# A change to a kernel

A Trainium2 kernel in raw Bass. Each change is traced through the code before it is run; then its result is given, and at the end why.

## The inputs

From the reference program:

~~~python
kernel_name = 'mk_decoder_preln_d1_seqx_r4_7b4e37'
~~~

The reference program's inputs, by name, type and shape:

~~~text
x: float32 [2, 512, 1024]
ctx_4096: float32 [2, 1024, 1024]
L0_attn_Wq: float32 [1024, 4096]
L0_attn_Wk: float32 [1024, 1024]
L0_attn_Wv: float32 [1024, 1024]
L0_attn_Wo: float32 [4096, 1024]
L0_xattn_x1_scale: float32 [1]
L0_xattn_x1_zp: float32 [1]
L0_xattn_x2_scale: float32 [1]
L0_xattn_x2_zp: float32 [1]
L0_ffn_A_w: float32 [512, 1024]
L0_ffn_B_w: float32 [1024, 512]
L0_ffn_Wq_w: float32 [16, 1024]
L0_ffn_keys: float32 [64, 16]
~~~

## The kernel

This version passes the check below. Parts that the changes do not touch are left out, as marked.

~~~python
from contextlib import ExitStack
import numpy as np
import concourse.bass as bass
from concourse import mybir
BACC = {"dynamic_dma_scratch_size": 2048}
P = 128
ALU = mybir.AluOpType
ACT = mybir.ActivationFunctionType
AX = mybir.AxisListType
F32 = mybir.dt.float32
F32R = mybir.dt.float32r
BF16 = mybir.dt.bfloat16
# ... lines 13 to 17 left out
EXPERTS, RANK, TOP_K, ROUTER = 64, 8, 16, 16
# ... lines 19 to 26 left out
PLACE = dict(zip(BODY, [2, 0, 1, 2, 0, 1, 0, 2, 1, 0]))
PIECES = 28
# ... lines 29 to 37 left out
def build(nc, x, ctx_in, Wq, Wk, Wv, Wo, x1s, x1z, x2s, x2z, A_w, B_w, Wr, keys, cos_in, sin_in, out,
          stages=3):
    NB, S, D = x.shape
    KT = D // P
    TT = NB * S // P
    TPB = TT // NB
    H = S
    x_t = x.rearrange("b (t p) d -> (b t) p d", p=P)
    out_t = out.rearrange("b (t p) d -> (b t) p d", p=P)
    def hold(es):
        def sb(name, shape, dt):
            return es.enter_context(nc.sbuf_tensor(name, shape, dt))
        def ps(name, shape, dt):
            return es.enter_context(nc.psum_tensor(name, shape, dt))
        def sem(name):
            return es.enter_context(nc.semaphore(name))
        return sb, ps, sem
    with ExitStack() as whole:
        sb, _, _ = hold(whole)
# ... lines 57 to 69 left out
        with ExitStack() as first:
            xn = [first.enter_context(nc.sbuf_tensor(f"xn_{n}", [P, KT, TT * P], F32R)) for n in ("hi", "lo")]
        NR = EXPERTS * RANK
        a_rows = sb("a_rows", [P, NR // P, D], F32)
        b_rows = sb("b_rows", [P, D // P, NR], F32)
        q2 = sb("q2", [P, NB * KT, D], BF16)
        banks = whole.enter_context(nc.psum_tensor("banks", [P, 8, 512], F32))
        q2_dram = nc.dram_tensor("q2_dram", [NB * D, D], BF16, kind="Internal").ap()
        shared = (resid, ident, identb, stats, moments, rstd, lnw, mean_rstd, scal, calc, scl, one, raw,
                  a_rows, b_rows, q2, banks, KT, TT, TPB, H)
# ... lines 80 to 89 left out
        _, _, sem = hold(es)
# ... lines 91 to 97 left out
class Links:
    def __init__(self, eng, s):
        self.eng, self.s, self.n = eng, s, 0
    def __call__(self, ins):
        self.n += 1
        ins.then_inc(self.s, 1)
# ... lines 104 to 108 left out
def quant_constants(nc, scal, calc, D, link):
# ... lines 110 to 115 left out
    link(nc.vector.tensor_tensor(S12, S1, S2, ALU.mult))
    nc.vector.tensor_tensor(T0, Z1M, S12, ALU.mult)
    link(nc.vector.tensor_tensor(T1, Z2M, S12, ALU.mult))
    nc.vector.tensor_scalar(COL, T0, -1.0, None, ALU.mult)
    nc.vector.tensor_scalar(ROW, T1, -1.0, None, ALU.mult)
    link(nc.vector.tensor_tensor(BOTH, T0, Z2M, ALU.mult))
    link(nc.vector.tensor_scalar(BOTH, BOTH, float(D), None, ALU.mult))
def row_scale_in(nc, moments, lnw, ts, var_ready):
    nc.vector.tensor_scalar(lnw[:, 0, ts], moments[:, ts, 1], EPS, None, ALU.add).then_inc(var_ready, 1)
def row_scale_out(nc, lnw, rstd, ts, link):
    link(nc.vector.reciprocal(lnw[:, 2, ts], lnw[:, 1, ts]))
    link(nc.vector.tensor_tensor(lnw[:, 3, ts], lnw[:, 0, ts], lnw[:, 2, ts], ALU.mult))
    link(nc.vector.tensor_tensor(lnw[:, 2, ts], lnw[:, 3, ts], lnw[:, 1, ts], ALU.add))
    link(nc.vector.tensor_scalar(lnw[:, 3, ts], lnw[:, 2, ts], 0.5, None, ALU.mult))
    link(nc.vector.reciprocal(rstd[:, ts], lnw[:, 3, ts]))
def attention(nc, held, es, x_t, Wq, Wk, Wv, Wo, cos_in, sin_in, quant_in, ctx_rows, q2_rows, A_w, B_w, xn,
              resid, ident, identb, stats, moments, rstd, lnw, mean_rstd, scal, calc, scl, one, raw,
              a_rows, b_rows, q2, banks, KT, TT, TPB, H):
    sb, psum, sem = held
    SCALE = float(HEAD) ** -0.5
    D = KT * P
    kT = [sb(f"kT_{n}", [P, 2, H], F32R) for n in ("hi", "lo")]
    vv = [sb(f"v_{n}", [P, 2, TPB, HEAD], F32R) for n in ("hi", "lo")]
    qo = [sb(f"qo_{n}", [P, HPG + 1, 2, H], F32R) for n in ("hi", "lo")]
    ring = [sb(f"ring_{n}", [P, 3, D], F32R) for n in ("hi", "lo")]
    prob = sb("prob", [P, 1280], F32)
    pT = [sb(f"pT_{n}", [P, 1280], F32R) for n in ("hi", "lo")]
# ... lines 143 to 151 left out
    score = banks[:, 0:3, :]
    turned = banks[:, 3:5, :]
    mixed = banks[:, 5, :]
    bank = [banks[:, 6, :], banks[:, 7, :]]
# ... lines 156 to 203 left out
    def source(g, name):
        if name[0] in "QKV":
# ... lines 206 to 208 left out
            return (w[:, bass.ds(head * HEAD, HEAD)].rearrange("(k p) c -> p k c", p=P), KT)
        half, pair = "AB".index(name[0]), int(name[1])
        return (Wo[bass.ds((g * HPG + 2 * pair) * HEAD, 2 * HEAD), half * 512:half * 512 + 512]
# ... lines 212 to 214 left out
    def _(sp):
# ... lines 216 to 226 left out
        for n, v in enumerate(quant_in):
            sp.dma_start(scal[:, n:n + 1], v.rearrange("(a b) -> a b", a=1).to_broadcast([P, 1])).then_inc(scal_in, 16)
# ... lines 229 to 240 left out
        for b in range(TT // TPB):
            if b == 1:
                sp.wait_ge(c_stored, 16 * 2 * GROUPS)
            else:
                sp.wait_ge(c_stored, 16 * KT)
            sp.dma_start(q2[:, b * KT:(b + 1) * KT, :],
# ... lines 247 to 249 left out
    def _(pool):
# ... lines 251 to 260 left out
        def split(n, name, slot):
            pool.wait_ge(block_hi, n + 1)
            nc.gpsimd.tensor_tensor(ring[1][:, PLACE[name], :], raw[:, slot, :],
                                    as32(ring[0][:, PLACE[name], :]), ALU.subtract).then_inc(block_lo, 1)
# ... lines 265 to 316 left out
    def _(act):
# ... lines 318 to 328 left out
        def ln_high(t):
            for n in (2 * t, 2 * t + 1):
                k0 = 4 * (n % 2)
                act.wait_ge(ln_turned, n + 1)
                nc.scalar.copy(xn[0][:, k0:k0 + 4, t * P:(t + 1) * P], ln_bank(score, turned, n)).then_inc(ln_hi, 1)
        def split(n, name, slot, uses, free):
# ... lines 335 to 339 left out
            nc.scalar.copy(ring[0][:, PLACE[name], :], raw[:, slot, :]).then_inc(block_hi, 1)
        def rope_high(n, dst):
            act.wait_ge(rope_sum, n + 1)
            nc.scalar.copy(dst, rope[:, 0, :]).then_inc(rope_hi, 1)
        def v_high(n, b):
            act.wait_ge(v_turned, n + 1)
            nc.scalar.copy(vv[0][:, b, :, :], turned[:, b, :].rearrange("p (j c) -> p j c", c=HEAD)).then_inc(v_hi, 1)
        def body(g, last):
# ... lines 348 to 358 left out
            def probs_high(u):
                for c in range(3):
# ... lines 361 to 363 left out
                    nc.scalar.copy(pT[0][:, CHUNKS[c][0]:CHUNKS[c][0] + CHUNK_WIDTH[c]],
# ... lines 365 to 371 left out
            def out_high(u):
                act.wait_ge(mix_done, ub + (u + 1))
                nc.scalar.copy(qo[0][:, o_place(u // 2), u % 2, :], mixed[:]).then_inc(o_hi, 1)
# ... lines 375 to 460 left out
    def _(dve):
        link = Links(dve, dve_link)
        def ln_low(n):
            t, k0 = n // 2, 4 * (n % 2)
            dve.wait_ge(ln_hi, n + 1)
            nc.vector.tensor_tensor(xn[1][:, k0:k0 + 4, t * P:(t + 1) * P], ln_bank(score, turned, n),
                                    as32(xn[0][:, k0:k0 + 4, t * P:(t + 1) * P]), ALU.subtract).then_inc(ln_lo, 1)
        def ln_rows(h):
# ... lines 469 to 471 left out
            nc.vector.scalar_tensor_tensor(mean_rstd[:, ts], moments[:, ts, 0], -1.0, rstd[:, ts],
                                           ALU.mult, ALU.mult).then_inc(scaled_mean, 1)
# ... lines 474 to 476 left out
        def ln_scale(t):
# ... lines 478 to 480 left out
            nc.vector.tensor_scalar(stage(t), resid[:, t, :], rstd[:, t:t + 1], mean_rstd[:, t:t + 1],
                                    ALU.mult, ALU.add).then_inc(ln_out_v, 1)
# ... lines 483 to 496 left out
        def rope_products(m, n):
            b = bank[m[1]]
# ... lines 499 to 501 left out
            nc.vector.tensor_tensor(rope[:, 0, :], b[:], cos[:], ALU.mult)
            nc.vector.tensor_tensor(rope[0:64, 1, :], b[64:128, :], sin[64:128, :], ALU.mult)
            (nc.vector.tensor_tensor(rope[64:128, 1, :], b[0:64, :], sin[0:64, :], ALU.mult)
             .then_inc(rope_parts, 1))
        def rope_low(n, hi, lo):
            dve.wait_ge(rope_hi, n + 1)
            nc.vector.tensor_tensor(lo, rope[:, 0, :], as32(hi), ALU.subtract).then_inc(rope_done, 1)
        def v_stage(m, n, b):
            dve.wait_ge(rope_done, n)
            dve.wait_ge(piece_done, m[0] + 1)
            nc.vector.tensor_copy(rope[:, b, :], bank[m[1]][:]).then_inc(v_staged, 1)
        def v_low(n, b):
            dve.wait_ge(v_hi, n + 1)
            nc.vector.tensor_tensor(vv[1][:, b, :, :], turned[:, b, :].rearrange("p (j c) -> p j c", c=HEAD),
                                    as32(vv[0][:, b, :, :]), ALU.subtract).then_inc(v_done, 1)
        def quant_rows(h):
# ... lines 518 to 520 left out
            link(nc.vector.tensor_scalar(scl[:, 0, ts], rstd[:, ts], calc[:, 0:1], None, ALU.mult))
            link(nc.vector.tensor_tensor(lnw[:, 2, ts], moments[:, ts, 0], scl[:, 0, ts], ALU.mult))
            nc.vector.tensor_scalar(scl[:, 1, ts], lnw[:, 2, ts], -1.0, scal[:, 1:2], ALU.mult,
                                    ALU.add).then_inc(scl_done, 1)
        def body(g, last):
            rb, ub = g * ROPED + 4, g * 8
            mb = 6 + PIECES * g if isinstance(g, int) else g * PIECES + 6
            def m(j):
                return mb + j, j % 2
            def probs_low(u):
                for c in range(3):
                    sl = slice(CHUNKS[c][0], CHUNKS[c][0] + CHUNK_WIDTH[c])
                    dve.wait_ge(pT_hi, ub * 3 + (3 * u + c + 1))
                    nc.vector.tensor_tensor(pT[1][:, sl], turned_chunk(turned, mixed, c), as32(pT[0][:, sl]),
                                            ALU.subtract).then_inc(pT_lo, 1)
# ... lines 536 to 546 left out
            def normalise(u):
# ... lines 548 to 550 left out
                for i in TILE_ORDER:
                    sl = slice(PROB_AT[i], PROB_AT[i] + P * (i + 1))
                    ins = nc.vector.tensor_scalar(prob[:, sl], prob[:, sl], inv[:, i:i + 1], None, ALU.mult)
                ins.then_inc(prob_done, 1)
            def out_low(u):
                dve.wait_ge(o_hi, ub + (u + 1))
                nc.vector.tensor_tensor(qo[1][:, o_place(u // 2), u % 2, :], mixed[:],
                                        as32(qo[0][:, o_place(u // 2), u % 2, :]), ALU.subtract).then_inc(o_lo, 1)
            def add_piece(j, t, half):
                dve.wait_ge(piece_done, mb + (j + 1))
                sl = slice(half * 512, half * 512 + 512)
                nc.vector.tensor_tensor(resid[:, t, sl], bank[j % 2][:], resid[:, t, sl], ALU.add).then_inc(added, 1)
# ... lines 563 to 596 left out
            def quant_ctx(j):
# ... lines 598 to 602 left out
                nc.vector.tensor_scalar(cq[:], spare[:], MAGIC + 255.0, MAGIC + MIDDLE,
                                        ALU.min, ALU.subtract).then_inc(c_quant, 1)
            w = first_wo(last)
            for half in range(2):
                for t in range(2 if half == 0 and last else 0, TT):
                    add_piece(w + half * TT + t, t, half)
                    if half == 0 and t == 0 and not last:
                        v_low(g * 2 + 3, 1)
                    if t == (3, 1)[half]:
                        quant_ctx(half)
                    if half == 1 and last:
# ... lines 614 to 647 left out
    def _(pe):
        PASSES = ((0, 0), (0, 1), (1, 0))
        pe.wait_ge(ident_made, 3)
        def ln_turn(t):
            pe.wait_ge(ln_out_v if by_vector[t] else ln_out, t // 2 + 1)
            for n in (2 * t, 2 * t + 1):
# ... lines 654 to 657 left out
                for k in range(4):
                    ins = nc.tensor.transpose(dst[:, k, :], stage(t)[:, (k0 + k) * P:(k0 + k + 1) * P], ident[:])
                ins.then_inc(ln_turned, 1)
        def project(par, name, b, n, steps=range(24)):
            place = PLACE[name]
            for s in steps:
# ... lines 664 to 667 left out
                ins = nc.tensor.matmul(bank[par][:], ring[a][:, place, k * P:(k + 1) * P],
                                       xn[c][:, k, b * H:(b + 1) * H], start=(s == 0), stop=(s == 23))
                if s == 23:
                    ins.then_inc(piece_done, 1)
        def turn_values(n, b):
            pe.wait_ge(v_staged, n + 1)
            for j in range(TPB):
                ins = nc.tensor.transpose(turned[:, b, j * P:(j + 1) * P], rope[:, b, j * P:(j + 1) * P], ident[:])
            ins.then_inc(v_turned, 1)
        def body(g, last):
            rb, ub = g * ROPED + 4, g * 8
            def scores(u):
# ... lines 680 to 683 left out
                for i in TILE_ORDER:
# ... lines 685 to 687 left out
                    for p, (a, e) in enumerate(PASSES):
                        ins = nc.tensor.matmul(dst, qo[a][:, h, b, i * P:(i + 1) * P], kT[e][:, b, 0:w],
                                               start=(p == 0), stop=(p == 2))
                    ins.then_inc(score_done, 1)
            def turn_probs(u):
# ... lines 693 to 696 left out
                for c in range(3):
                    dst = turned_chunk(turned, mixed, c)
                    for j in CHUNKS[c][1]:
                        for i in range(j, TPB):
                            col = KEYS_AT[j] - CHUNKS[c][0] + (i - j) * P
                            ins = nc.tensor.transpose(dst[:, col:col + P],
                                                      prob[:, PROB_AT[i] + j * P:PROB_AT[i] + (j + 1) * P], ident[:])
                    ins.then_inc(turn_done, 1)
            def mix(u):
# ... lines 706 to 708 left out
                for j in range(TPB):
                    w = H - j * P
                    for p, (a, c) in enumerate(PASSES):
                        ins = nc.tensor.matmul(mixed[:, j * P:H], vv[a][:, b, j, :],
                                               pT[c][:, KEYS_AT[j]:KEYS_AT[j] + w],
                                               start=(j == 0 and p == 0), stop=(j == TPB - 1 and p == 2))
                ins.then_inc(mix_done, 1)
            def filler(u, steps):
                name = ("Q1", "Q1", "Q2", "Q2", "Q3", "Q3", "Q0'", "Q0'", "K'", "K'", "V'", "V'")[u]
                n = number(g, name, True) if last else g * len(BODY) + (3 + BODY.index(name))
                if steps[0] == 0:
                    if u < 2:
                        pe.wait_ge(added, g * (2 * TT) + 1)
                    else:
                        pe.wait_ge(rope_parts, rb + (u - 1))
                project(u % 2, name, u % 2, n, steps)
            def out_part(j, t, half, pairs, opens=True, closes=True):
                if opens:
                    before = j - 2 - (6 if last else first_wo(last))
                    if before >= 0:
                        pe.wait_ge(added, g * (2 * TT) + (before + 2))
                    elif last:
                        pe.wait_ge(rope_parts, rb + (j - 1))
                    else:
                        pe.wait_ge(v_staged, g * 2 + (before + 5))
                for pair in pairs:
                    name = "AB"[half] + str(pair)
                    if t == 0:
                        n = number(g, name, True) if last else g * len(BODY) + (3 + BODY.index(name))
                        pe.wait_ge(block_lo, n + 1)
                    for k in (2 * pair, 2 * pair + 1):
                        for p, (a, c) in enumerate(PASSES):
                            ins = nc.tensor.matmul(
                                bank[j % 2][:], qo[a][:, o_place(k), t // TPB, (t % TPB) * P:(t % TPB + 1) * P],
                                ring[c][:, PLACE[name], (k % 2) * 512:(k % 2) * 512 + 512],
                                start=(opens and k == 2 * pairs[0] and p == 0),
                                stop=(closes and k == 2 * pairs[-1] + 1 and p == 2))
                if closes:
                    ins.then_inc(piece_done, 1)
                elif half == 0 and t == TT - 1:
                    ins.then_inc(a0_used, 1)
            def early(e):
                out_part(6 + e, e, 0, (0,))
            for u in range(8):
                scores(u)
                some = u < 6 or not last
                if some:
                    filler(u, range(0, 6))
                else:
                    early(3 * (u - 6))
                if u > 0:
                    mix(u - 1)
                if some:
                    filler(u, range(6, 24))
                else:
                    early(3 * (u - 6) + 1)
                    early(3 * (u - 6) + 2)
                turn_probs(u)
            w = first_wo(last)
            if not last:
                filler(8, range(24))
            else:
                pe.wait_ge(o_lo, ub + 7)
                out_part(w, 0, 0, (1,))
                out_part(w + 1, 1, 0, (1,))
            mix(7)
            if not last:
                filler(9, range(24))
                filler(10, range(24))
                filler(11, range(24))
                turn_values(g * 2 + 2, 0)
            if last:
                out_part(w + 2, 2, 0, (1,))
                out_part(w + 3, 3, 0, (1,))
            pe.wait_ge(o_lo, ub + 8)
            def out_pair(t, half):
                for pair in range(2):
                    for n in (t, t + 1):
                        out_part(w + half * TT + n, n, half, (pair,), opens=pair == 0, closes=pair == 1)
            if last:
                for t in range(4, EARLY):
                    out_part(w + t, t, 0, (1,))
                out_pair(TT - 2, 0)
            for half in range(1 if last else 0, 2):
# ... lines 793 to 801 stand in the diff
        project(0, "Q0'", 0, 0)
        project(1, "K'", 0, 1, range(0, 9))
        ln_turn(4)
        ln_turn(5)
        project(1, "K'", 0, 1, range(9, 24))
        ln_turn(6)
        ln_turn(7)
        pe.wait_ge(rope_parts, 1)
        project(0, "V'", 0, 2)
        pe.wait_ge(ln_lo, 2 * TT)
        pe.wait_ge(rope_parts, 2)
        project(1, "Q0'", 1, 0, range(0, 9))
        turn_values(0, 0)
        project(1, "Q0'", 1, 0, range(9, 24))
        project(0, "K'", 1, 1)
        pe.wait_ge(rope_parts, 3)
        project(1, "V'", 1, 2)
        turn_values(1, 1)
        with pe.Fori(0, GROUPS - 1) as g:
            body(g, False)
        body(GROUPS - 1, True)
        pe.wait_ge(masked_done, 4 * 8 * GROUPS)
        pe.wait_ge(one_made, 1)
        for n in range(2 * TT // TPB):
            if n % 2 == 0:
                pe.wait_ge(q2_in[n // 2], 16)
            for k in range(KT):
                nc.tensor.matmul(banks[:, n, :], one[:], q2[:, (n // 2) * KT + k, (n % 2) * 512:(n % 2) * 512 + 512],
                                 start=(k == 0), stop=(k == KT - 1))
def ln_bank(score, turned, n):
    b = score[:, n % 4, :] if n % 4 < 3 else turned[:, 0, :]
    return b.rearrange("p (k c) -> p k c", c=P)
def turned_chunk(turned, mixed, c):
    return turned[:, c, :] if c < 2 else mixed[:, 0:256]
def mix_and_experts(nc, held, es, out_t, Wr, keys, resid, ident, identb, stats, moments, rstd, lnw, mean_rstd,
                    scal, calc, scl, one, raw, a_rows, b_rows, q2, banks, KT, TT, TPB, H):
    sb, _, sem = held
    D = KT * P
    N = EXPERTS * RANK
    NT = N // P
# ... lines 842 to 850 stand in the diff
    kraw = sb("kraw", [EXPERTS, ROUTER], F32)
    keysT = sb("keysT", [ROUTER, EXPERTS], F32)
    v1 = raw
    q1 = sb("q1", [P, 2, D], BF16)
    q1T = sb("q1T", [P, 2, KT, P], BF16)
    part = sb("part", [P, 2, 512], F32)
    norm = sb("norm", [P, D], F32)
    xe = [sb(f"xe_{n}", [P, KT, P], F32R) for n in ("hi", "lo")]
    zg = sb("zg", [P, N], F32)
    zT = [sb(f"zT_{n}", [P, NT, P], F32R) for n in ("hi", "lo")]
    seen = sb("seen", [P, EXPERTS], F32)
    left = sb("left", [P, 2, EXPERTS], F32)
# ... lines 863 to 871 stand in the diff
    r_in, k_in = sem("r_in"), sem("k_in")
    dve_link = sem("dve_link_e")
    v_scaled, v_quant, q_turned, q_copied = sem("v_scaled"), sem("v_quant"), sem("q_turned"), sem("q_copied")
    f_turned, f_hi, f_lo = sem("f_turned"), sem("f_hi"), sem("f_lo")
    p_done = sem("p_done")
    col_done = sem("col_done")
    summed, row_done = sem("summed"), sem("row_done")
    col_added = sem("col_added")
    m_read, m_added = sem("m_read"), sem("m_added")
# ... lines 881 to 908 stand in the diff
    LB = {f: n for n, f in enumerate(lb_order)}
    PB = {f: n for n, f in enumerate(pb_order)}
    def target(kind, f):
        if kind == "x":
            return [x[:, 4 * (f % 2):4 * (f % 2) + 4, :] for x in xe]
        if kind == "a":
            return [x[:, 4 * (f % 2):4 * (f % 2) + 4, (f // 2) * P:(f // 2 + 1) * P] for x in aT]
        if kind == "b":
            return [x[:, :, f * P:(f + 1) * P] for x in bT]
        return [x[:] for x in zT]
    def filled(kind, f):
        return lb[LB[kind, f] % 2]
    block = es.enter_context(nc.Block())
    @block.sync
    def _(sp):
        sp.dma_start(kraw[:], keys).then_inc(k_in, 16)
        sp.dma_start(rraw[:], Wr).then_inc(r_in, 16)
        for t in range(TT):
            sp.wait_ge(o_added, 2 * t + 2)
            sp.dma_start(out_t[t], resid[:, t, :]).then_inc(stored, 16)
        sp.wait_ge(stored, 16 * TT)
    @block.gpsimd
    def _(pool):
        for t in range(TT):
            pool.wait_ge(col_done, 2 * (t // TPB + 1))
            if t >= 2:
                pool.wait_ge(v_scaled, t - 1)
            nc.gpsimd.tensor_tensor(resid[:, t, :], resid[:, t, :], colterm[:, t // TPB, :], ALU.add).then_inc(col_added, 1)
    @block.scalar
    def _(act):
        def scale_tile(t):
            act.wait_ge(v_quant, t - 1)
            nc.scalar.activation(v1[:, t % 2, :], resid[:, t, :], ACT.Identity, bias=scl[:, 1, t:t + 1],
                                 scale=scl[:, 0, t:t + 1]).then_inc(v_scaled, 1)
        def copy_turned(t):
            act.wait_ge(q_turned, t + 1)
            if t >= 2:
                act.wait_ge(p_done, PB["mul", 2 * (t - 2) + 1] + 1)
            nc.scalar.copy(q1T[:, t % 2, :, :], qb).then_inc(q_copied, 1)
        def high(kind, f):
            act.wait_ge(f_turned, LB[kind, f] + 1)
            if kind == "x" and f >= 2:
                act.wait_ge(z_done, f // 2)
            if kind == "z" and f >= 1:
                act.wait_ge(p_done, PB["out", 2 * f - 1] + 1)
            if kind == "k":
                nc.scalar.copy(keysT[:], filled(kind, f)[0:ROUTER, 0, 0:EXPERTS]).then_inc(f_hi, 1)
            else:
                nc.scalar.copy(target(kind, f)[0], filled(kind, f)).then_inc(f_hi, 1)
        def read_product(t):
            for half in range(2):
                m = 2 * t + half
                act.wait_ge(p_done, PB["mul", m] + 1)
                act.wait_ge(row_done, t + 1)
                if m >= 2:
                    act.wait_ge(m_added, m - 1)
                nc.scalar.activation(part[:, half, :], pb[PB["mul", m] % 2], ACT.Identity,
                                     bias=rowterm[:, t:t + 1], scale=S12).then_inc(m_read, 1)
        def root(t):
            act.wait_ge(var3, t + 1)
            nc.scalar.activation(lnw[:, 1, t:t + 1], lnw[:, 0, t:t + 1], ACT.Sqrt).then_inc(root3, 1)
        def normalise(t):
            act.wait_ge(scale3, t + 1)
            if t >= 1:
# ... lines 973 to 1008 stand in the diff
    def _(dve):
        link = Links(dve, dve_link)
        def quantise(t):
            if t >= 2:
                dve.wait_ge(v_scaled, t - 1)
            link(nc.vector.tensor_scalar(v1[:, t % 2, :], v1[:, t % 2, :], MAGIC, MAGIC, ALU.add, ALU.max))
            if t >= 2:
                dve.wait_ge(q_turned, t - 1)
            nc.vector.tensor_scalar(q1[:, t % 2, :], v1[:, t % 2, :], MAGIC + 255.0, MAGIC + MIDDLE,
                                    ALU.min, ALU.subtract).then_inc(v_quant, 1)
        def low(kind, f):
            dve.wait_ge(f_hi, LB[kind, f] + 1)
            if kind == "k":
                dve.wait_ge(f_lo, LB[kind, f])
                dve.sem_inc(f_lo, 1)
                return
            h, l = target(kind, f)
            nc.vector.tensor_tensor(l, filled(kind, f), h.bitcast(F32), ALU.subtract).then_inc(f_lo, 1)
        def column_term(n):
            nc.vector.tensor_scalar(colterm[:, n // 2, (n % 2) * 512:(n % 2) * 512 + 512], banks[:, n, :],
                                    COL, BOTH, ALU.mult, ALU.add).then_inc(col_done, 1)
        def add_product(t):
            dve.wait_ge(summed, t + 1)
            nc.vector.tensor_scalar(rowterm[:, t:t + 1], rb[:, t, 0:1], ROW, None, ALU.mult).then_inc(row_done, 1)
            dve.wait_ge(col_added, t + 1)
            for half in range(2):
                sl = slice(half * 512, half * 512 + 512)
                dve.wait_ge(m_read, 2 * t + half + 1)
                nc.vector.tensor_tensor(resid[:, t, sl], part[:, half, :], resid[:, t, sl], ALU.add).then_inc(m_added, 1)
            dve.wait_ge(m_added, 2 * t + 2)
            row_stats(nc, resid, stats, moments, t, link)
            row_scale_in(nc, moments, lnw, slice(t, t + 1), var3)
        def scale_of(t):
            dve.wait_ge(root3, t + 1)
            row_scale_out(nc, lnw, rstd, slice(t, t + 1), link)
# ... lines 1044 to 1051 stand in the diff
            link(nc.vector.match_replace(left[:, 0, :], top[:, 0, :], seen[:], NEVER))
            link(nc.vector.max(top[:, 1, :], left[:, 0, :]))
            link(nc.vector.match_replace(left[:, 1, :], top[:, 1, :], left[:, 0, :], NEVER))
            dve.wait_ge(exp_done, t + 1)
            link(nc.vector.scalar_tensor_tensor(weight[:, 1, :], left[:, 1, :], NEVER, weight[:, 0, :],
# ... lines 1057 to 1105 stand in the diff
        add_out(TT - 1)
    @block.tensor
    def _(pe):
        def pb_free(kind, f):
            n = PB[kind, f] - 2
            if n < 0:
                return
            was = pb_order[n][0]
            pe.wait_ge({"mul": m_read, "out": o_added}[was], sum(x[0] == was for x in pb_order[:n + 1]))
        def turn_fill(kind, f):
            b = filled(kind, f)
            if LB[kind, f] >= 2:
                pe.wait_ge(f_lo, LB[kind, f] - 1)
            if kind == "x":
                if f % 2 == 0:
                    pe.wait_ge(n_done, f // 2 + 1)
                blocks = [(b[:, k, :], norm[:, (4 * (f % 2) + k) * P:(4 * (f % 2) + k + 1) * P]) for k in range(4)]
            elif kind == "a":
                blocks = [(b[:, k, :], a_rows[:, f // 2, (4 * (f % 2) + k) * P:(4 * (f % 2) + k + 1) * P])
                          for k in range(4)]
            elif kind == "b":
                blocks = [(b[:, j, :], b_rows[:, f, j * P:(j + 1) * P]) for j in range(NT)]
            elif kind == "k":
                pe.wait_ge(k_in, 16)
                blocks = [(b[0:ROUTER, 0, 0:EXPERTS], kraw[:])]
            else:
                pe.wait_ge(z_gated, f + 1)
                blocks = [(b[:, j, :], zg[:, j * P:(j + 1) * P]) for j in range(NT)]
            for dst, src in blocks:
                rows = src.shape[0]
                ins = nc.tensor.transpose(dst, src, ident[0:rows, 0:rows])
            ins.then_inc(f_turned, 1)
        def turn_quantised(t):
            pe.wait_ge(v_quant, t + 1)
            if t >= 1:
                pe.wait_ge(q_copied, t)
            for k in range(KT):
                ins = nc.tensor.transpose(qb[:, k, :], q1[:, t % 2, k * P:(k + 1) * P], identb[:])
            ins.then_inc(q_turned, 1)
        def multiply(t):
            pe.wait_ge(q_copied, t + 1)
            for k in range(KT):
# ... lines 1148 to 1154 stand in the diff
                    ins = nc.tensor.matmul(pb[PB["mul", 2 * t + half] % 2], q1T[:, t % 2, k, :],
                                           q2[:, (t // TPB) * KT + k, half * 512:half * 512 + 512],
                                           start=(k == 0), stop=(k == KT - 1))
                ins.then_inc(p_done, 1)
# ... lines 1159 to 1182 stand in the diff
                pb_free("out", 2 * t + half)
                for j in range(NT):
                    for p, (a, c) in enumerate(PASSES):
                        ins = nc.tensor.matmul(pb[PB["out", 2 * t + half] % 2], zT[a][:, j, :],
# ... lines 1187 to 1214 stand in the diff
        turn_fill("z", TT - 1)
        expand(TT - 1)
def rope_tables():
    inv_freq = (np.float32(1.0) / np.power(np.float32(ROPE_THETA), np.arange(0, HEAD, 2, dtype=np.float32) / np.float32(HEAD))).astype(np.float32)
    freqs = np.outer(np.arange(512, dtype=np.float32), inv_freq).astype(np.float32)
    cos = np.cos(freqs).T
    sin = np.sin(freqs).T
    return (np.ascontiguousarray(np.concatenate([cos, cos]), np.float32),
            np.ascontiguousarray(np.concatenate([sin, -sin]), np.float32))
_INS = ["x", "ctx_4096", "L0_attn_Wq", "L0_attn_Wk", "L0_attn_Wv", "L0_attn_Wo", "L0_xattn_x1_scale",
        "L0_xattn_x1_zp", "L0_xattn_x2_scale", "L0_xattn_x2_zp", "L0_ffn_A_w", "L0_ffn_B_w",
        "L0_ffn_Wq_w", "L0_ffn_keys"]
def kernel(**inputs):
    import concourse.bacc as bacc
    from concourse.bass_utils import run_bass_kernel_spmd
    nc = bacc.Bacc("TRN2", target_bir_lowering=False, num_devices=1, **BACC)
    arrays = {f"in_{n}": np.ascontiguousarray(inputs[n]) for n in _INS}
    arrays["in_cos"], arrays["in_sin"] = rope_tables()
    args = [nc.dram_tensor(n, a.shape, mybir.dt.from_np(a.dtype), kind="ExternalInput").ap() for n, a in arrays.items()]
    x = arrays["in_x"]
    out = nc.dram_tensor("out", x.shape, F32, kind="ExternalOutput").ap()
    build(nc, *args, out)
    r = run_bass_kernel_spmd(nc, [arrays], core_ids=[0])
    return r.results[0]["out"]
~~~

## The check

Each version is built for the chip and then run in the instruction-level simulator with its race detector on. The run must end, and the outputs must be finite and agree with the reference within bounds. A version can fail by a data race, a semaphore race, a deadlock, NaN or inf, wrong values, a read of memory that it has not written, or a refusal by the build. The simulator fills memory that was never written with NaN and refuses most reads of bytes that still belong to an earlier tile.

## Change 1, to the kernel above

~~~diff
--- before.py
+++ after.py
@@ -793,9 +793,10 @@
                 out_pair(0, half)
                 if half == 0 and not last:
                     turn_values(g * 2 + 3, 1)
-                for t in range(2, TT - 2):
+                for t in range(2, TT - 2 if half == 0 else TT):
                     out_part(w + half * TT + t, t, half, (0, 1))
-                out_pair(TT - 2, half)
+                if half == 0:
+                    out_pair(TT - 2, half)
         for t in range(TPB):
             ln_turn(t)
         pe.wait_ge(ln_lo, TT)
@@ -842,9 +843,10 @@
     NB = TT // TPB
     AHEAD = 2
     PASSES = ((0, 0), (0, 1), (1, 0))
-    aT = [sb(f"aT_{n}", [P, KT, N], F32R) for n in ("hi", "lo")]
+    wT = [sb(f"wT_{n}", [P, KT, EXPERTS + N], F32R) for n in ("hi", "lo")]
     bT = [sb(f"bT_{n}", [P, NT, D], F32R) for n in ("hi", "lo")]
-    mT = [sb(f"mT_{n}", [P, KT, EXPERTS], F32R) for n in ("hi", "lo")]
+    mT = [x[:, :, 0:EXPERTS] for x in wT]
+    aT = [x[:, :, EXPERTS:] for x in wT]
     colterm = sb("colterm", [P, NB, D], F32)
     rowterm = sb("rowterm", [P, TT], F32)
     rraw = sb("rraw", [ROUTER, D], F32)
@@ -863,9 +865,11 @@
     weight = sb("weight", [P, 3, EXPERTS], F32)
     top = sb("top", [P, 2, 8], F32)
     peak = sb("peak", [P, 3], F32)
-    zb = banks[:, 0, :]
-    sbk = banks[:, 1, :]
-    pb = [banks[:, 2, :], banks[:, 3, :]]
+    pb = [banks[:, 0, :], banks[:, 1, :]]
+    HALF = (EXPERTS + N) // 2
+    EXPERTS_A = (HALF - EXPERTS) // RANK
+    hb = [banks[:, 2, :], banks[:, 3, :]]
+    mb = hb[0]
     lb = [banks[:, n, :].rearrange("p (k c) -> p k c", c=P) for n in (4, 5)]
     qb = banks[:, 6, :].bitcast(BF16).rearrange("p (k c) -> p k c", c=P)
     rb = banks[:, 7, 0:2 * TT].rearrange("p (t c) -> p t c", c=2)
@@ -881,28 +885,27 @@
     var3, root3, scale3 = sem("var3"), sem("root3"), sem("scale3")
     n_done = sem("n_done")
     mT_done, mT_hi, mT_lo = sem("mT_done"), sem("mT_hi"), sem("mT_lo")
-    s_done, s_read = sem("s_done"), sem("s_read")
+    s_read = sem("s_read")
     z_done, z_gated = sem("z_done"), sem("z_gated")
     peak_done, exp_done = sem("peak_done"), sem("exp_done_e")
     o_added, stored = sem("o_added"), sem("stored")
     Z1, S12 = scal[:, 1:2], calc[:, 4:5]
     COL, ROW, BOTH = (calc[:, n:n + 1] for n in (5, 6, 7))
     turns = range(-AHEAD, TT)
-    a_turn = {-2: range(2, 4), -1: range(4, 8)}
-    lb_order, pb_order = [("a", 0), ("a", 1)], []
+    lb_order, pb_order = [("a", f) for f in range(4)], []
     for i in turns:
         if i >= 0:
             lb_order += [("x", 2 * i), ("x", 2 * i + 1)]
-        lb_order += [("a", f) for f in a_turn.get(i, ())]
         if i + AHEAD < TT:
             pb_order += [("mul", 2 * (i + AHEAD)), ("mul", 2 * (i + AHEAD) + 1)]
         if i == -1:
-            lb_order += [("k", 0)]
+            lb_order += [("a", f) for f in range(4, 8)] + [("k", 0)]
+        if i == 0:
+            lb_order += [("b", f) for f in range(6)]
+        if i == 1:
+            lb_order += [("b", f) for f in range(6, 8)]
         if i >= 1:
             lb_order += [("z", i - 1)]
-        if i == 0:
-            lb_order += [("b", f) for f in range(KT)]
-        if i >= 1:
             pb_order += [("out", 2 * (i - 1)), ("out", 2 * (i - 1) + 1)]
     lb_order += [("z", TT - 1)]
     pb_order += [("out", 2 * TT - 2), ("out", 2 * TT - 1)]
@@ -973,36 +976,44 @@
                 act.wait_ge(f_turned, LB["x", 2 * t - 1] + 1)
             nc.scalar.activation(norm[:], resid[:, t, :], ACT.Identity, bias=mean_rstd[:, t:t + 1],
                                  scale=rstd[:, t:t + 1]).then_inc(n_done, 1)
-        high("a", 0)
-        high("a", 1)
+        def highs(kind, fills):
+            for f in fills:
+                high(kind, f)
+        highs("a", range(2))
         copy_turned(0)
+        highs("a", range(2, 4))
+        copy_turned(1)
         for i in turns:
             if i >= 0:
-                high("x", 2 * i)
-                high("x", 2 * i + 1)
+                highs("x", (2 * i, 2 * i + 1))
             if 2 <= i + 4 < TT:
                 scale_tile(i + 4)
             if 0 <= i + 1 < TT:
                 normalise(i + 1)
-            for f in a_turn.get(i, ()):
-                high("a", f)
+            if i == -1:
+                highs("a", range(4, 8))
+            if i == 0:
+                highs("b", range(2))
             if i + AHEAD < TT:
                 read_product(i + AHEAD)
             if i == -1:
                 high("k", 0)
                 act.wait_ge(mT_done, 1)
-                nc.scalar.copy(mT[0][:], sbk.rearrange("p (k e) -> p k e", e=EXPERTS)).then_inc(mT_hi, 1)
+                nc.scalar.copy(mT[0], mb.rearrange("p (k e) -> p k e", e=EXPERTS)).then_inc(mT_hi, 1)
+            if i == 1:
+                highs("b", range(6, 8))
             if i >= 1:
                 high("z", i - 1)
             if i + AHEAD < TT:
                 root(i + AHEAD)
+            if i == 0:
+                highs("b", range(2, 4))
             if i >= 0:
                 act.wait_ge(peak_done, i + 1)
                 nc.scalar.activation(weight[:, 0, :], seen[:], ACT.Exp, bias=peak[:, 0:1]).then_inc(exp_done, 1)
             if i == 0:
-                for f in range(KT):
-                    high("b", f)
-            if i + 3 < TT:
+                highs("b", range(4, 6))
+            if i >= -1 and i + 3 < TT:
                 copy_turned(i + 3)
         high("z", TT - 1)
     @block.vector
@@ -1044,8 +1055,8 @@
             nc.vector.scalar_tensor_tensor(mean_rstd[:, t:t + 1], moments[:, t, 0:1], -1.0, rstd[:, t:t + 1],
                                            ALU.mult, ALU.mult).then_inc(scale3, 1)
         def gate(t):
-            dve.wait_ge(s_done, t + 1)
-            nc.vector.tensor_copy(seen[:], sbk[:, 0:EXPERTS]).then_inc(s_read, 1)
+            dve.wait_ge(z_done, t + 1)
+            nc.vector.tensor_copy(seen[:], hb[0][:, 0:EXPERTS]).then_inc(s_read, 1)
             dve.wait_ge(s_read, t + 1)
             link(nc.vector.max(top[:, 0, :], seen[:]))
             nc.vector.tensor_scalar(peak[:, 0:1], top[:, 0, 0:1], -1.0, None, ALU.mult).then_inc(peak_done, 1)
@@ -1057,49 +1068,60 @@
                                                 ALU.is_equal, ALU.mult, accum_out=peak[:, 1:2]))
             link(nc.vector.reciprocal(peak[:, 2:3], peak[:, 1:2]))
             link(nc.vector.tensor_scalar(weight[:, 2, :], weight[:, 1, :], peak[:, 2:3], SCALING, ALU.mult, ALU.mult))
-            dve.wait_ge(z_done, t + 1)
             if t >= 1:
                 dve.wait_ge(f_turned, LB["z", t - 1] + 1)
-            nc.vector.tensor_tensor(zg[:].rearrange("p (e r) -> p e r", r=RANK),
-                                    zb.rearrange("p (e r) -> p e r", r=RANK),
-                                    weight[:, 2, :].unsqueeze(2).to_broadcast([P, EXPERTS, RANK]),
-                                    ALU.mult).then_inc(z_gated, 1)
+            for bank, at, lo, hi in ((hb[0], EXPERTS, 0, EXPERTS_A), (hb[1], 0, EXPERTS_A, EXPERTS)):
+                n = hi - lo
+                ins = nc.vector.tensor_tensor(
+                    zg[:, lo * RANK:hi * RANK].rearrange("p (e r) -> p e r", r=RANK),
+                    bank[:, at:at + n * RANK].rearrange("p (e r) -> p e r", r=RANK),
+                    weight[:, 2, lo:hi].unsqueeze(2).to_broadcast([P, n, RANK]), ALU.mult)
+            ins.then_inc(z_gated, 1)
         def add_out(t):
             for half in range(2):
                 sl = slice(half * 512, half * 512 + 512)
                 n = PB["out", 2 * t + half]
                 dve.wait_ge(p_done, n + 1)
                 nc.vector.tensor_tensor(resid[:, t, sl], pb[n % 2], resid[:, t, sl], ALU.add).then_inc(o_added, 1)
+        def lows(kind, fills):
+            for f in fills:
+                low(kind, f)
         quantise(0)
-        low("a", 0)
-        low("a", 1)
-        for n in range(2 * NB):
-            column_term(n)
+        column_term(0)
+        column_term(1)
+        lows("a", range(2))
         quantise(1)
+        column_term(2)
+        column_term(3)
+        lows("a", range(2, 4))
         for i in turns:
             if i >= 0:
-                low("x", 2 * i)
-                low("x", 2 * i + 1)
+                lows("x", (2 * i, 2 * i + 1))
             if 2 <= i + 4 < TT:
                 quantise(i + 4)
-            for f in a_turn.get(i, ()):
-                low("a", f)
+            if i == -1:
+                lows("a", range(4, 8))
+            if i == 0:
+                lows("b", range(2))
             if i + AHEAD < TT:
                 add_product(i + AHEAD)
             if i == -1:
                 low("k", 0)
                 dve.wait_ge(mT_hi, 1)
-                nc.vector.tensor_tensor(mT[1][:], sbk.rearrange("p (k e) -> p k e", e=EXPERTS),
-                                        mT[0][:].bitcast(F32), ALU.subtract).then_inc(mT_lo, 1)
+                nc.vector.tensor_tensor(mT[1], mb.rearrange("p (k e) -> p k e", e=EXPERTS),
+                                        mT[0].bitcast(F32), ALU.subtract).then_inc(mT_lo, 1)
+            if i == 1:
+                lows("b", range(6, 8))
             if i >= 1:
                 low("z", i - 1)
             if i + AHEAD < TT:
                 scale_of(i + AHEAD)
+            if i == 0:
+                lows("b", range(2, 4))
             if i >= 0:
                 gate(i)
             if i == 0:
-                for f in range(KT):
-                    low("b", f)
+                lows("b", range(4, 6))
             if i >= 1:
                 add_out(i - 1)
         low("z", TT - 1)
@@ -1148,7 +1170,7 @@
                 ins = nc.tensor.matmul(rb[:, t, :], q1T[:, t % 2, k, :], one[:, 0:2], start=(k == 0), stop=(k == KT - 1))
             ins.then_inc(summed, 1)
             if t == 0:
-                pe.wait_ge(col_done, 2 * NB)
+                pe.wait_ge(col_done, 2)
             for half in range(2):
                 pb_free("mul", 2 * t + half)
                 for k in range(KT):
@@ -1159,24 +1181,25 @@
         def router_matrix():
             pe.wait_ge(r_in, 16)
             pe.wait_ge(f_hi, LB["k", 0] + 1)
+            pe.wait_ge(col_done, 2 * NB)
             for k in range(KT):
-                ins = nc.tensor.matmul(sbk[:, k * EXPERTS:(k + 1) * EXPERTS], rraw[:, k * P:(k + 1) * P], keysT[:],
+                ins = nc.tensor.matmul(mb[:, k * EXPERTS:(k + 1) * EXPERTS], rraw[:, k * P:(k + 1) * P], keysT[:],
                                        start=True, stop=True)
             ins.then_inc(mT_done, 1)
-        def hidden(t):
-            pe.wait_ge(f_lo, LB["x", 2 * t + 1] + 1)
-            if t == 0:
-                pe.wait_ge(mT_lo, 1)
-            else:
-                pe.wait_ge(s_read, t)
-                pe.wait_ge(z_gated, t)
-            for k in range(KT):
+        def hidden(t, ks):
+            if ks[0] == 0:
+                pe.wait_ge(f_lo, LB["x", 2 * t + 1] + 1)
+                if t == 0:
+                    pe.wait_ge(mT_lo, 1)
+                else:
+                    pe.wait_ge(z_gated, t)
+            for k in ks:
                 for p, (a, c) in enumerate(PASSES):
-                    edge = dict(start=(k == 0 and p == 0), stop=(k == KT - 1 and p == 2))
-                    scores = nc.tensor.matmul(sbk[:, 0:EXPERTS], xe[a][:, k, :], mT[c][:, k, :], **edge)
-                    ins = nc.tensor.matmul(zb, xe[a][:, k, :], aT[c][:, k, :], **edge)
-            scores.then_inc(s_done, 1)
-            ins.then_inc(z_done, 1)
+                    for n in range(2):
+                        ins = nc.tensor.matmul(hb[n][:, 0:HALF], xe[a][:, k, :], wT[c][:, k, n * HALF:(n + 1) * HALF],
+                                               start=(k == 0 and p == 0), stop=(k == KT - 1 and p == 2))
+            if ks[-1] == KT - 1:
+                ins.then_inc(z_done, 1)
         def expand(t):
             pe.wait_ge(f_lo, LB["z", t] + 1)
             for half in range(2):
@@ -1187,28 +1210,37 @@
                                                bT[c][:, j, half * 512:half * 512 + 512],
                                                start=(j == 0 and p == 0), stop=(j == NT - 1 and p == 2))
                 ins.then_inc(p_done, 1)
-        turn_fill("a", 0)
-        turn_fill("a", 1)
+        def turn_fills(kind, fills):
+            for f in fills:
+                turn_fill(kind, f)
+        turn_fills("a", range(2))
         turn_quantised(0)
+        turn_fills("a", range(2, 4))
+        turn_quantised(1)
         for i in turns:
             if i >= 0:
-                turn_fill("x", 2 * i)
-                turn_fill("x", 2 * i + 1)
-            for f in a_turn.get(i, ()):
-                turn_fill("a", f)
+                turn_fills("x", (2 * i, 2 * i + 1))
             if i + AHEAD < TT:
                 multiply(i + AHEAD)
             if i == -1:
+                turn_fills("a", range(4, 8))
                 turn_fill("k", 0)
                 router_matrix()
+            if i == 0:
+                turn_fills("b", range(2))
+            if i == 1:
+                turn_fills("b", range(6, 8))
             if i >= 1:
                 turn_fill("z", i - 1)
             if i >= 0:
-                hidden(i)
+                hidden(i, range(0, KT // 2))
             if i == 0:
-                for f in range(KT):
-                    turn_fill("b", f)
-            if i + 3 < TT:
+                turn_fills("b", range(2, 4))
+            if i >= 0:
+                hidden(i, range(KT // 2, KT))
+            if i == 0:
+                turn_fills("b", range(4, 6))
+            if i >= -1 and i + 3 < TT:
                 turn_quantised(i + 3)
             if i >= 1:
                 expand(i - 1)
~~~

### Trace

1. Hunks, in order. Sizes: TT=8 (`ln_turn(7)`), TPB=4, NB=2, KT=8, N=512.
- Attention: for half 1, `out_pair(TT - 2, half)` becomes `out_part` for t=6,7 (banks 6/7, `added`, `piece_done`, ring).
- `aT` and `mT` become views of `wT` [P,8,576].
- `pb` moves to banks 0,1; `hb` is banks 2,3; `mb` is bank 2; HALF=288, EXPERTS_A=28.
- `s_done` goes; `lb_order` is reordered.
- ScalarE: fills regrouped, `copy_turned(1)` moved ahead of the loop.
- `gate` waits on `z_done`, reads `hb[0]`; the gating becomes two instructions.
- VectorE: `column_term`, lows regrouped.
- `multiply(0)` waits `col_done` 2 instead of 4.
- `router_matrix` waits `col_done` 4; `hidden` is split in two, without the `s_read` wait.
- TensorE: fills regrouped, `turn_quantised(1)` moved ahead of the loop.

2. Attention hunk. Pieces still close as t=0..7, so `piece_done` counts are unchanged. Each piece opens on `added` at `before + 2`; `filler` waits `added` at 1 for g=0, which implies an offset of one, so this names the add of piece j-2, the same bank. Block B0 is now read after piece t=6 closes. The ring release waits are left out; the printed lines show no fault.

3. Layout. `wT` holds 64+512 columns, the same bytes as before. `hb[0]` gets `wT` columns 0:288: 64 scores, then 224 = 28 experts × 8. `hb[1]` gets 288:576 = 36 experts × 8. The gating reads `hb[0][64:288]` into `zg[0:224]` and `hb[1][0:288]` into `zg[224:512]`. Each matmul writes 288 fp32 columns, inside one bank; each VectorE instruction has one PSUM input. `hidden(0)` waits `f_lo` 11 (a0..a7 are 0..7) and `mT_lo`, so all of `wT` is written first.

4. Fill order. LB: a0–a7=0–7, k=8, x0,x1=9,10, b0–b5=11–16, x2,x3=17,18, b6,b7=19,20, z0=21. TensorE, ScalarE and VectorE each issue fills in exactly this sequence, so `f_turned`, `f_hi`, `f_lo` counts match LB. `expand(0)` waits `f_lo` 22, covering b7.

5. Deadlock?
- Prologue: a2, a3 wait `f_lo` 1, 2, given before `quantise(1)`. `turn_quantised(1)` needs `v_quant` 2, `q_copied` 1; both come without anything later on TensorE.
- i=-1: `multiply(1)` needs `m_read` 1, 2 from `read_product(0)`; a4–a7 follow on all three engines; `copy_turned(2)` needs `p_done` 2.
- i=0: b2, b3 wait `f_lo` 12, 13, given before `add_product(2)`. The second half of `hidden(0)` has no wait, so `z_done` 1 reaches `gate(0)`. The Exp precedes high b4, and `gate(0)` precedes low b4; b4, b5 need `f_lo` 14, 15, given before `gate(0)`.
- i=1: z0 needs `f_lo` 20 and `z_gated` 1, both earlier on VectorE.
- i=7: on TensorE only x14, x15, z6, `hidden(7)`, `expand(6)` remain in the turn, then z7 and `expand(7)` after the loop, each waiting on earlier work.
No cycle appears.

6. Banks 0–3 hold the column sums at entry. `column_term(0)`, `(1)` read banks 0, 1; `multiply(0)` writes them behind `pe.wait_ge(col_done, 2)`. Bank 2 is rewritten behind `pe.wait_ge(col_done, 2 * NB)`, and bank 3 later still on TensorE. `mb` is read by ScalarE after `mT_done`, by VectorE after `mT_hi`, and overwritten after `mT_lo`. The transposes between the halves of `hidden` go to banks 4, 5 and leave the open groups in 2, 3 alone.

7. Removed `s_read` wait on TensorE. `gate` itself waits `s_read` t+1 before the gating, so `z_gated` implies it. `z_gated` sits only on the second gating instruction. The Trainium skill, "VectorE: DVE Perf Modes", has the next operation, if it is held, start after the pipe of the previous one empties, yet warns that this is no visibility fence. The `hb[0]` read is likely finished; the `zg[0:224]` write has no increment of its own and stays a small doubt.

8. Moved `copy_turned(1)`: what did its old position order? `q1T[:, 1]` has no earlier reader, and `qb` is guarded by `q_copied` 1. But `q_copied` is also the only wait at the head of `multiply`:
`pe.wait_ge(q_copied, t + 1)`, then `matmul(rb[:, t, :], ...)` into bank 7, all 128 partitions.
The reader of bank 7 is `add_product`: `dve.wait_ge(summed, t + 1)`, then `tensor_scalar(rowterm[:, t:t + 1], rb[:, t, 0:1], ...)` with `row_done`.
Before the change `copy_turned(1)` closed turn i=-2 on ScalarE, after `read_product(0)` and its `act.wait_ge(row_done, 1)`. So `q_copied` 2 implied that the read of `rb[:, 0]` had finished.

9. Is the write of `rb[:, 1, :]` still ordered against that read?
- ScalarE now gives `q_copied` 2 before the loop, ahead of any `row_done` wait.
- TensorE waits after `summed` 1: `col_done` 2, given in VectorE's prologue; `pb_free` for mul 0, 1 returns at n<0; then `q_copied` 2. Fills a4–a7 now come after `multiply(1)`. The `m_read` waits of `multiply(1)` come after its `rb` matmuls.
- The latest VectorE count known to TensorE at that point is `v_quant` 2, from before `add_product(0)`.
- In the other direction, the read waits only `summed` 1, not 2.
Nothing orders them. The bytes differ (columns 0 against 2:4), but bank and quadrants are shared. The Trainium skill, "PSUM — Partial Sum Buffer", states that a TensorE write and a VectorE read in one bank and quadrant collide even at disjoint columns, and that guarding must be by bank. This is an unguarded bank conflict.

10. Later trips. `multiply(2)` waits `q_copied` 3; `copy_turned(2)` follows `read_product(1)`, which waits `row_done` 2. `multiply(7)` waits `q_copied` 8, after `read_product(6)`. Only t=1 has lost the edge. The `start` flag clears bits, not data, so `rb[:, 0]` keeps its value if the accesses do not overlap.

11. Remaining: `xe` is rewritten behind `z_done` f//2, which now marks the end of both halves. `zg` is rewritten behind `f_turned` for z(t-1). `col_done` has one incrementing engine.

12. Weighing. Counts, indices and waits elsewhere close. The missing order on bank 7 between `multiply(1)` and `add_product(0)` is in the program on every schedule; whether it is reported depends on conflicts being judged by bank, since the bytes are disjoint. The ring release of step 2 would be met earlier but rests on unseen lines, and step 7 is a lesser doubt; both would be data races too. The forecast is a data race, as a PSUM bank conflict on bank 7.

Verdict before the run: it fails with a data race (chance of passing: 33 in 100).

### Result

The version failed with a data race.

~~~text
PsumBankConflict: PSUM bank conflict (core 0): DVE READ(banks) and the earlier PE WRITE(banks) both use PSUM bank 7, partitions 0-31, and nothing orders them: the earlier instruction is PE instruction #6240 and engine DVE is only synchronized with PE instructions through #6216.
Prior Instruction I-4987 :  PE Matmult out=[dt.float32@banks_set+3586:[[4096, 128], [1, 2]]] in=[dt.bfloat16@one_set:[[128, 128], [1, 2]], dt.bfloat16@q1T_set+1920:[[2048, 128], [1, 128]]] start_tensor_calc=False stop_tensor_calc=True tile_size=(128, 128) tile_position=(0, 0)  update:S[summed]++1
Current Instruction I-4398 : DVE TensorScalarPtr wait:S[summed]>=1 out=[dt.float32@rowterm_set:[[8, 128], [1, 1]]] in=[dt.float32@banks_set+3584:[[4096, 128], [1, 1]], dt.float32@calc_set+6:[[10, 128], [1, 1]]] op0=AluOpType.mult reverse0=False op1=AluOpType.bypass reverse1=False apply_transpose=False is_tensor_scalar_addr=False is_scalar_tensor_tensor=False is_tensor_tensor_scan=False negate_second_output=False  update:S[row_done]++1
~~~

## Trying a fix

Steps 8 and 9 found this fault. The VectorE read at banks offset 3584 is `rb[:, 0, 0:1]` in `add_product(0)`, which waits only `summed` 1. The TensorE write at 3586 is `rb[:, 1, :]` in `multiply(1)`, both in bank 7. A repair must make `multiply` wait on `row_done` itself.

~~~diff
--- before.py
+++ after.py
@@ -1167,4 +1167,6 @@
         def multiply(t):
             pe.wait_ge(q_copied, t + 1)
+            if t >= 1:
+                pe.wait_ge(row_done, t)
             for k in range(KT):
                 ins = nc.tensor.matmul(rb[:, t, :], q1T[:, t % 2, k, :], one[:, 0:2], start=(k == 0), stop=(k == KT - 1))
~~~

`row_done` t marks the end of the read of `rb[:, t - 1]`, so bank 7 is free before each later sum. `add_product(t - 1)` needs only `summed` t and fills and quantising that TensorE has already served, so no cycle arises; for t from 2 the order already held. `row_done` has one incrementing engine, so its count is plain. A fault hidden behind this one, in the gating or later fills, is the remaining risk; none shows in the printed lines. Chance of passing: 87 in 100.

The patched version passed the check.

The run confirms that the order on bank 7 was the only fault the check met; the patched version was not run on a chip. The patch cures it. It holds `multiply(1)` until that read has finished, and so also behind what VectorE does before the read, `quantise(2)` included. "must" is too strong: with `copy_turned(1)` back at the end of turn i=-2 on ScalarE, behind `read_product(0)`, `q_copied` 2 would again imply `row_done` 1. A wait for `row_done` 1 in `copy_turned(1)` at its new place would deadlock: `add_product(0)` follows `quantise(2)`, which waits for `v_scaled` 1, and `scale_tile(2)` gives that only after `copy_turned(1)`. The try's list of what `add_product(t - 1)` needs is also incomplete, since `v_scaled` 1 comes from ScalarE and not from TensorE. `scale_tile(2)` needs nothing that TensorE issues after the new wait, so there is still no cycle.

## Why change 1 failed

The deciding rule comes from the Trainium skill, "PSUM — Partial Sum Buffer": a TensorE write and a VectorE read in one bank and quadrant collide even at disjoint columns. Before the change, `q_copied` 2 followed `read_product(0)` and its `row_done` wait. By the same page, two such accesses that overlap on a chip raise a collision error, and the read mostly gets wrong data.

The trace in hindsight. Steps 8 and 9 decided it and hold. The open point of step 12, whether the checker judges by bank when the bytes are disjoint, is settled: it does. Step 2 rested on left-out lines (the ring release) and on an inferred offset of `added`. The doubt in step 7 was the first gating write to `zg[0:224]`, which has no increment of its own. The patched version keeps both the attention hunk and the gating unchanged and passes, so the checker accepts them; that settles nothing about the chip.

To carry over. When an instruction that increments a semaphore moves earlier on its engine, list the waits it no longer follows and check what its consumers relied on through them. For PSUM, test the lost order by bank and quadrant, not by bytes.
